# A change to a kernel

A Trainium2 kernel in Tile for eight cores. Each change is traced through the code before it is run; then its result is given, and at the end why.

## The inputs

From the reference program:

~~~python
kernel_name = 'mk_adaln_d1_jaxref_r8_4522d5'
~~~

The reference program's inputs, by name, type and shape, before any split over the cores:

~~~text
L0_attn_x: bfloat16 [4, 512, 128]
L0_attn_Wq: bfloat16 [128, 128]
L0_attn_bq: bfloat16 [128]
L0_attn_Wk: bfloat16 [128, 128]
L0_attn_bk: bfloat16 [128]
L0_attn_Wv: bfloat16 [128, 128]
L0_attn_bv: bfloat16 [128]
L0_attn_Wo: bfloat16 [128, 128]
L0_attn_bo: bfloat16 [128]
L0_attn_gamma: bfloat16 [128]
L0_attn_beta: bfloat16 [128]
L0_ffn_gate_w: bfloat16 [128, 8]
L0_ffn_gate_b: bfloat16 [8]
L0_ffn_w1: bfloat16 [8, 128, 512]
L0_ffn_b1: bfloat16 [8, 512]
L0_ffn_w2: bfloat16 [8, 512, 128]
L0_ffn_b2: bfloat16 [8, 128]
L0_ffn_ln_g: bfloat16 [128]
L0_ffn_ln_b: bfloat16 [128]
L0_c: bfloat16 [4, 128]
L0_wmod: bfloat16 [128, 768]
~~~

## The kernel

This version passes the check below.

~~~python
from itertools import count
import numpy as np
import ml_dtypes
from concourse import mybir
import concourse.bass as bass
import concourse.tile as tile
F = mybir.ActivationFunctionType
A = mybir.AluOpType
ET = mybir.EngineType
BF = mybir.dt.bfloat16
F32 = mybir.dt.float32
GROUPS = [list(range(8))]
EPS = 1e-5
TEMP = 0.9
SCALE = 1.0 / float(np.sqrt(8.0))
NEG = -1.0e37
def input_shard_spec():
    return {
        "L0_attn_x": (("core_a", "core_b"), None, None),
        "L0_c": (("core_a", "core_b"), None),
    }
def _consts():
    p = np.arange(128)
    ident = np.eye(128)
    ones_v = np.zeros((128, 4, 32))
    for v in range(4):
        ones_v[:, v, 8 * v : 8 * v + 8] = 1.0
    qmask = np.zeros((128, 4))
    for v in range(4):
        qmask[:, v] = (p // 8) % 4 == v
    ind = np.zeros((128, 4, 128))
    for c in range(4):
        ind[c::32, c] = 1.0
    return np.concatenate([ident, qmask, ones_v.reshape(128, 128), ind.reshape(128, 512)], axis=1)
def _masks():
    p = np.arange(128)
    kc, kp = p // 64, p % 64
    q = np.arange(64)
    return np.stack([np.where(2 * kp[:, None] + kc[:, None] <= 2 * q[None, :] + par, 0.0, NEG) for par in range(2)])
def kernel(tc, ins, outs):
    nc = tc.nc
    x, out = ins["L0_attn_x"], outs[0]
    w1, w2 = ins["L0_ffn_w1"], ins["L0_ffn_w2"]
    P = 128
    cst_np = _consts().astype(ml_dtypes.bfloat16)
    NCST = cst_np.shape[1]
    cst_d = nc.inline_tensor(cst_np, name="cst")
    msk_d = nc.inline_tensor(_masks().astype(ml_dtypes.bfloat16), name="msk")
    idf_d = nc.inline_tensor(np.eye(128, dtype=np.float32), name="idf")
    with (
        tc.sbuf_pool(name="c", bufs=1) as cp,
        tc.sbuf_pool(name="wk", bufs=2) as wk,
        tc.sbuf_pool(name="big", bufs=3) as bp,
        tc.psum_pool(name="ps", bufs=1) as pp,
        tc.manual_schedule(engines={ET.PE, ET.Activation, ET.DVE, ET.Pool, ET.SP}),
    ):
        spare = []
        def ps_S():
            if spare:
                spare.append(spare.pop(0))
                return spare[-1]
            return pp.tile([P, 1024], F32, name="S", tag="S", bufs=2)
        turn = count()
        def ps_m(shape, dt=F32, name="m"):
            return pp.tile(shape, dt, name=name, tag="ma" if held or next(turn) % 2 else "mb", bufs=1)
        held = []
        def ps_acc(i):
            return held[2 * i] if held else pp.tile([P, 512], F32, name="po", tag=("O", "Sm")[i], bufs=1)
        def sb(shape, dt, name):
            return cp.tile(shape, dt, name=name)
        fin = [sb([P, 128], BF, f"fin{t}") for t in range(2)]
        every = [sb([P, 8, 128], BF, f"every{t}") for t in range(2)]
        xa = sb([P, 2, 256], BF, "xa")
        cst = sb([P, NCST], BF, "cst")
        ccol = sb([P, 1], BF, "ccol")
        bq = sb([P, 1], F32, "bq")
        mask = sb([P, 64], BF, "mask")
        wq, wkk, wv, wo = (sb([P, 128], BF, n) for n in ("wq", "wkk", "wv", "wo"))
        wmod = sb([P, 768], BF, "wmod")
        bv = sb([P, 128], BF, "bv")
        rows = sb([P, 4, 128], BF, "rows")
        bo = sb([1, 128], BF, "bo")
        gwf = sb([P, 8], F32, "gwf")
        gbr = sb([P, 8], F32, "gbr")
        b1t = sb([100, 2, 128], BF, "b1t")
        b2 = sb([P, 128], BF, "b2")
        w1s = sb([P, 8, 512], BF, "w1s")
        w2s = sb([P, 8, 4, 128], BF, "w2s")
        idf = sb([P, 128], F32, "idf")
        xo = sb([P, 2, 128], BF, "xo")
        def rowb(name):
            return ins[name][:].partition_broadcast(P)
        def colv(ap):
            return ap.rearrange("(p o) -> p o", o=1)
        nc.scalar.preload_act_table_set("natural_log_exp_and_others")
        nc.sync.dma_start(out=xa[:], in_=x[0].rearrange("(h p c) d -> p h (c d)", h=2, c=2))
        nc.scalar.dma_start(out=ccol[:], in_=colv(ins["L0_c"][0, :]))
        nc.scalar.dma_start(out=wmod[:], in_=ins["L0_wmod"][:, :])
        nc.scalar.dma_start(out=cst[:, 0:260], in_=cst_d[:, 0:260])
        pid_sp = nc.sync.partition_id()
        par_sp = pid_sp % 2
        nc.sync.dma_start(out=mask[:].unsqueeze(1), in_=msk_d.rearrange("r k q -> k r q")[:, bass.ds(par_sp, 1), :])
        nc.gpsimd.dma_start(out=wkk[:], in_=ins["L0_attn_Wk"][:, :])
        nc.gpsimd.dma_start(out=wq[:], in_=ins["L0_attn_Wq"][:, :])
        nc.gpsimd.dma_start(out=bq[:], in_=colv(ins["L0_attn_bq"][:]))
        nc.gpsimd.dma_start(out=wv[:], in_=ins["L0_attn_Wv"][:, :])
        nc.gpsimd.dma_start(out=bv[:], in_=rowb("L0_attn_bv"))
        nc.sync.dma_start(out=rows[:, 0, :], in_=rowb("L0_attn_gamma"))
        nc.sync.dma_start(out=rows[:, 1, :], in_=rowb("L0_attn_beta"))
        xv = x[0].rearrange("(t p r) d -> p t r d", t=2, r=2)
        nc.sync.dma_start(out=xo[:].unsqueeze(2), in_=xv[:, :, bass.ds(par_sp, 1), :])
        nc.sync.dma_start(out=wo[:], in_=ins["L0_attn_Wo"][:, :])
        nc.sync.dma_start(out=bo[:], in_=ins["L0_attn_bo"][:].rearrange("(o d) -> o d", o=1))
        nc.sync.dma_start(out=w1s[:], in_=w1[:, :, :].rearrange("e d f -> d e f"))
        nc.sync.dma_start(out=cst[0:100, 260:], in_=cst_d[0:100, 260:])
        nc.gpsimd.dma_start(out=gwf[:], in_=ins["L0_ffn_gate_w"][:, :])
        nc.gpsimd.dma_start(out=gbr[:], in_=rowb("L0_ffn_gate_b"))
        ident = cst[:, 0:128]
        qmask = cst[:, 128:132]
        onesv = cst[:, 132:260].rearrange("p (v m) -> p v m", v=4)
        ind = cst[:, 260:772]
        dz = sb([P, 512], BF, "dz")
        nc.vector.memset(dz[:], 0.0)
        epst = sb([P, 1], F32, "epst")
        nc.vector.memset(epst[:], EPS)
        vz = sb([P, 4, 544], BF, "vz")
        nc.vector.memset(vz[:], 0.0)
        onec = sb([P, 128], BF, "onec")
        nc.vector.memset(onec[:], 1.0)
        sel = sb([P, 16, 128], F32, "sel")
        ones = sb([1, 128], BF, "ones")
        nc.vector.memset(ones[:], 1.0)
        zt = [sb([P, 128], BF, f"zt{t}") for t in range(2)]
        mhalf = sb([P, 2], F32, "mhalf")
        nc.vector.memset(mhalf[:], -0.5)
        nc.vector.memset(b1t[:], 0.0)
        nc.vector.memset(b2[:], 0.0)
        b1v = ins["L0_ffn_b1"][:, :].rearrange("(g h) (c p) -> h c g p", h=4, c=4)
        for hh in range(4):
            nc.sync.dma_start(out=b1t[32 * hh : 32 * hh + 4], in_=b1v[hh])
        nc.sync.dma_start(out=idf[:], in_=idf_d[:, :])
        nc.sync.dma_start(out=b2[0:8, :], in_=ins["L0_ffn_b2"][:, :])
        nc.sync.dma_start(out=rows[:, 2, :], in_=rowb("L0_ffn_ln_g"))
        nc.sync.dma_start(out=rows[:, 3, :], in_=rowb("L0_ffn_ln_b"))
        nc.sync.dma_start(out=w2s[:], in_=w2[:, :, :].rearrange("e (c p) d -> p e c d", c=4))
        bcb = sb([P, 2, 4], BF, "bcb")
        nc.sync.dma_start(
            out=bcb[:], in_=ins["L0_ffn_b1"][2:4, :].rearrange("e (c p) -> p e c", c=4), allow_slow_non_contiguous=True
        )
        warm = pp.tile([P, 512], F32, name="warm", tag="O", bufs=1)
        def dummy(n, w=512):
            for _ in range(n):
                nc.tensor.matmul(warm[:, 0:w], dz[:, 0:128], dz[:, 0:w], start=True, stop=True)
        pid_pe = nc.tensor.partition_id()
        par_pe = pid_pe % 2
        dummy(5)
        def ln_stats(src, n, tag):
            st = wk.tile([P, n, 6], F32, name="st" + tag)
            for i in range(n):
                nc.vector.bn_stats(st[:, i, :], src(i))
            return st
        def ln_aggr(st, n, tag):
            mv = wk.tile([P, n, 2], F32, name="mv" + tag)
            for i in range(n):
                nc.vector.bn_aggr(mv[:, i, :], st[:, i, :])
            return mv
        def ln_rows(src, n, tag):
            return ln_aggr(ln_stats(src, n, tag), n, tag)
        def rstd_act(mv, n, tag):
            ln = wk.tile([P, n], F32, name="ln" + tag)
            rs = wk.tile([P, n], F32, name="rs" + tag)
            nc.scalar.activation(ln[:], mv[:, :, 1], F.Ln, bias=epst[:])
            nc.scalar.activation(rs[:], ln[:], F.Exp, scale=-0.5)
            return rs
        def rstd_pool(mv, n, tag):
            rs = wk.tile([P, n], F32, name="rs" + tag)
            ve = wk.tile([P, n], F32, name="ve" + tag)
            nc.vector.tensor_scalar(ve[:], mv[:, :, 1], EPS, None, op0=A.add)
            nc.gpsimd.tensor_tensor(rs[:], ve[:], mhalf[:, 0:n], op=A.pow)
            return rs
        hT = sb([P, 2, 2, 2, 64], BF, "hT")
        kT = sb([P, 2, 2, 128], BF, "kT")
        qT = sb([P, 4, 2, 128], BF, "qT")
        cf = sb([P, 4], F32, "cf")
        silu = sb([P, 1], BF, "silu")
        modc = sb([P, 4], F32, "modc")
        pm = ps_m([P, 4], name="pm")
        sa, ca1, sbc, cb1 = (modc[:, i : i + 1] for i in range(4))
        def xrow(h):
            return lambda i: xa[:, h, 128 * i : 128 * i + 128]
        def z_op(z, h, mv, rs):
            for i in range(2):
                nc.vector.tensor_scalar(z[:, i, :], xrow(h)(i), mv[:, i, 0:1], rs[:, i : i + 1], op0=A.subtract, op1=A.mult)
        nc.scalar.activation(cf[:, 0:1], ccol[:], F.Exp, scale=-1.0)
        st0 = wk.tile([P, 2, 6], F32, name="sta0")
        mv0 = wk.tile([P, 2, 2], F32, name="mva0")
        ln0 = wk.tile([P, 2], F32, name="lna0")
        rs0 = wk.tile([P, 2], F32, name="rsa0")
        for i in range(2):
            nc.vector.bn_stats(st0[:, i, :], xrow(0)(i))
        for i in range(2):
            nc.vector.bn_aggr(mv0[:, i, :], st0[:, i, :])
            nc.scalar.activation(ln0[:, i : i + 1], mv0[:, i, 1:2], F.Ln, bias=epst[:])
        nc.vector.tensor_scalar(cf[:, 1:2], cf[:, 0:1], 1.0, None, op0=A.add)
        for i in range(2):
            nc.scalar.activation(rs0[:, i : i + 1], ln0[:, i : i + 1], F.Exp, scale=-0.5)
        nc.vector.reciprocal(cf[:, 2:3], cf[:, 1:2])
        nc.vector.tensor_tensor(silu[:], ccol[:], cf[:, 2:3], op=A.mult)
        for i, ch in enumerate((0, 1, 3, 4)):
            nc.tensor.matmul(pm[:, i : i + 1], wmod[:, 128 * ch : 128 * ch + 128], silu[:], start=True, stop=True)
        z0 = wk.tile([P, 2, 128], BF, name="z")
        z_op(z0, 0, mv0, rs0)
        qm3 = sb([P, 2], F32, "qm3")
        nc.gpsimd.tensor_copy(qm3[:, 0:1], qmask[:, 3:4])
        nc.gpsimd.tensor_tensor(qm3[:, 1:2], bq[:], qm3[:, 0:1], op=A.mult)
        nc.vector.tensor_copy(modc[:, 0::2], pm[:, 0::2])
        nc.vector.tensor_scalar(modc[:, 1::2], pm[:, 1::2], 1.0, None, op0=A.add)
        def h_half(h, z):
            pt = ps_m([P, 2, 128], BF, name="pt")
            for i in range(2):
                nc.tensor.transpose(pt[:, i, :], z[:, i, :], ident)
            nc.vector.tensor_scalar(
                hT[:, h].rearrange("d j c i -> d c j i"), pt[:].rearrange("d c (j i) -> d c j i", j=2), ca1, sa, op0=A.mult, op1=A.add
            )
        def fill(ap, k, start=True):
            for i in range(k):
                nc.tensor.matmul(ap, dz[:, 0:128], dz[:, 0 : ap.shape[-1]], start=start and i == 0, stop=True, skip_group_check=True)
        pk1 = []
        def k_half(h, eng, k=0):
            pk = ps_m([P, 256], name="pk")
            fill(pk[:], k)
            nc.tensor.matmul(pk[:], wkk[:], hT[:, h].rearrange("d j c i -> d (j c i)"), start=True, stop=True)
            if eng is None:
                pk1.append(pk)
            elif eng == "act":
                nc.scalar.activation(kT[:, h].rearrange("d c p -> d (c p)"), pk[:], F.Copy)
            else:
                nc.vector.tensor_copy(kT[:, h].rearrange("d c p -> d (c p)"), pk[:])
        def q_half(h):
            pq = ps_m([P, 128], name="pq")
            hv = hT[:, h].rearrange("d j c i -> d j (c i)")
            nc.tensor.matmul(pq[:].rearrange("e (j i) -> e j i", j=2), wq[:], hv[:, :, bass.ds(par_pe * 64, 64)], start=True, stop=True)
            nv = 4
            if h == 0:
                nv = 3
                pq2 = warm[:, 0:128]
                nc.tensor.matmul(pq2.rearrange("e (j i) -> e j i", j=2), wq[:], hv[:, :, bass.ds(par_pe * 64, 64)], start=True, stop=True)
                nc.scalar.activation(qT[:, 3, h, :], pq2, F.Identity, bias=qm3[:, 1:2], scale=qm3[:, 0:1])
            nc.vector.scalar_tensor_tensor(
                qT[:, 0:nv, h, :],
                pq[:].unsqueeze(1).to_broadcast([P, nv, 128]),
                bq[:],
                qmask[:, 0:nv].unsqueeze(2).to_broadcast([P, nv, 128]),
                op0=A.add,
                op1=A.mult,
            )
        def v_half(h):
            pv = ps_m([P, 2, 128], name="pv")
            for i in range(2):
                nc.tensor.matmul(pv[:, i, :], hT[:, h, i].rearrange("d c i -> d (c i)"), wv[:], start=True, stop=True)
            for i in range(2):
                dst = vz[:, 2 * h + i, :].rearrange("p (v x) -> p v x", x=136)[:, :, 0:128].rearrange("p v (g m) -> p v g m", g=4)[:, :, :, 0:8]
                nc.vector.tensor_tensor(
                    dst,
                    pv[:, i, :].rearrange("p (g v d) -> p v g d", g=4, v=4),
                    bv[:].rearrange("p (g v d) -> p v g d", g=4, v=4),
                    op=A.add,
                )
        vzm = vz[:, :, 0:512].rearrange("p j (v g m) -> p j v g m", v=4, g=4)
        st1 = wk.tile([P, 2, 6], F32, name="sta1")
        nc.vector.bn_stats(st1[:, 0, :], xrow(1)(0))
        h_half(0, z0)
        dummy(1)
        dummy(1, 256)
        nc.vector.bn_stats(st1[:, 1, :], xrow(1)(1))
        mv1 = ln_aggr(st1, 2, "a1")
        ve1 = wk.tile([P, 2], F32, name="ve1")
        nc.vector.tensor_scalar(ve1[:], mv1[:, :, 1], EPS, None, op0=A.add)
        k_half(0, "act")
        q_half(0)
        steps = [(t, j, gp) for t in range(2) for j in range(2 + 2 * t) for gp in range(2)]
        S_of, P_of, O_of = {}, {}, {}
        def width(t, j):
            return 64 if j == 2 * t + 1 else 128
        after = {8, 9, 10}
        keep = sb([P, 64], BF, "keep")
        nc.gpsimd.tensor_scalar(keep[:], mask[:], -1.0, None, op0=A.is_ge)
        def masked(n):
            t, j, gp = steps[n]
            return j >= 2 * t and (n not in after or spare)
        def alloc_S(n):
            t, j, gp = steps[n]
            w = width(t, j)
            diag = masked(n)
            if n == 2 and not spare:
                Sv = [ps_acc(i)[:, 0:256].rearrange("k (v q) -> k v q", v=4) for i in range(2)]
                for g2 in range(2):
                    nc.tensor.matmul(Sv[g2], ident, mask[:].unsqueeze(1).to_broadcast([P, 4, 64]), start=True, stop=False, skip_group_check=True)
                S_of[n] = Sv
                return
            S = ps_S()
            if w == 128:
                Sv = S[:].rearrange("k (g v q) -> k g v q", g=2, v=4)
            else:
                Sv = S[:].rearrange("k (g x) -> k g x", g=2)[:, :, 0:256].rearrange("k g (v q) -> k g v q", v=4)
            if diag:
                for g2 in range(2):
                    nc.tensor.matmul(
                        Sv[:, g2, :, 0:64], ident, mask[:].unsqueeze(1).to_broadcast([P, 4, 64]), start=True, stop=False, skip_group_check=True
                    )
            S_of[n] = Sv
        def emit_S(n):
            t, j, gp = steps[n]
            w = width(t, j)
            q0 = 128 - w
            diag = masked(n)
            if n not in S_of:
                alloc_S(n)
            Sv = S_of[n]
            for g2 in range(2):
                g = 2 * gp + g2
                lh = kT[32 * g : 32 * g + 32, j // 2, j % 2, :]
                o = Sv[g2] if isinstance(Sv, list) else Sv[:, g2]
                nc.tensor.matmul(o, lh, qT[32 * g : 32 * g + 32, :, t, q0:], start=not diag, stop=True, skip_group_check=True)
        def emit_exp(n):
            t, j, gp = steps[n]
            w = width(t, j)
            pT = bp.tile([P, 2, 4, w], BF, name="pT", tag=f"pT{w}", bufs=6)
            Sv = S_of.pop(n)
            if isinstance(Sv, list):
                for g2 in range(2):
                    nc.scalar.activation(pT[:, g2], Sv[g2], F.Exp, scale=SCALE)
            else:
                nc.scalar.activation(pT[:], Sv, F.Exp, scale=SCALE)
            P_of[n] = pT
            if n in after and not spare:
                part = pT[:, :, :, 0:64].rearrange("k g v q -> k (g v) q")
                nc.vector.tensor_tensor(part, part, keep[:].unsqueeze(1).to_broadcast([P, 8, 64]), op=A.mult)
        def emit_PV(t, j, n, vs=range(4)):
            w = width(t, j)
            q0 = 128 - w
            if j == 0 and 0 in vs:
                O_of[t] = (ps_acc(0), ps_acc(1))
            po, psm = O_of[t]
            pts = [P_of[n - 1], P_of[n]]
            last = j == 2 * t + 1
            for v in vs:
                st = j == 0 and v == 0
                en = last and v == 3
                for g in range(4):
                    nc.tensor.matmul(
                        po[32 * g : 32 * g + 32, q0:128], vzm[:, j, v, g, :], pts[g // 2][:, g % 2, v, :], start=st, stop=en, skip_group_check=True
                    )
                for g in range(4):
                    nc.tensor.matmul(
                        psm[32 * g : 32 * g + 32, q0:128], onesv[:, v, :], pts[g // 2][:, g % 2, v, :], start=st, stop=en, skip_group_check=True
                    )
        G1 = sb([P, 128], F32, "G1")
        B1 = sb([P, 128], F32, "B1")
        G3 = sb([P, 128], F32, "G3")
        B3 = sb([P, 128], F32, "B3")
        xb = sb([P, 2, 128], F32, "xb")
        x1 = sb([P, 2, 128], F32, "x1")
        x1b = sb([P, 2, 128], F32, "x1b")
        pg = sb([P, 2, 8], F32, "pg")
        pgT = sb([P, 2, 128], BF, "pgT")
        acc = [sb([P, 128], F32, f"acc{t}") for t in range(2)]
        accb = [sb([P, 128], F32, f"accb{t}") for t in range(2)]
        sg = sb([P, 2, 128], F32, "sg")
        gg = sb([P, 2, 128], F32, "gg")
        gr = sb([P, 2, 128], F32, "gr")
        silub = sb([P, 128], BF, "silub")
        silo = sb([P, 128], BF, "silo")
        def mod_rows_a():
            nc.gpsimd.tensor_tensor(cf[:, 3:4], ccol[:], cf[:, 2:3], op=A.mult)
            nc.gpsimd.tensor_copy(silub[:], cf[:, 3:4].to_broadcast([P, 128]))
            nc.gpsimd.tensor_tensor(silo[:], cf[:, 3:4].to_broadcast([P, 128]), silub[:], op=A.subtract)
        def mod_rows_b():
            pr = ps_m([P, 2, 128], name="pr")
            for i, ch in enumerate((2, 5)):
                nc.tensor.matmul(pr[:, i, :], silub[:], wmod[:, 128 * ch : 128 * ch + 128], start=True, stop=False)
                nc.tensor.matmul(pr[:, i, :], silo[:], wmod[:, 128 * ch : 128 * ch + 128], start=False, stop=True)
            nc.vector.tensor_copy(gr[:], pr[:])
        def clamp_lo(i):
            nc.gpsimd.tensor_scalar(sg[:, i, :], gr[:, i, :], 0.0, 0.5, op0=A.is_ge, op1=A.subtract)
        def clamp_hi(i):
            g, s_, o = gr[:, i, :], sg[:, i, :], gg[:, i, :]
            nc.gpsimd.tensor_tensor(o, g, s_, op=A.mult)
            nc.gpsimd.tensor_scalar(o, o, 0.125, 4.0, op0=A.max, op1=A.mult)
            if i == 1:
                return
            nc.gpsimd.tensor_tensor(o, o, s_, op=A.mult)
        def mod_rows_c():
            clamp_lo(0)
            clamp_hi(0)
            nc.gpsimd.tensor_tensor(G1[:], gg[:, 0, :], rows[:, 0, :], op=A.mult)
            nc.gpsimd.tensor_tensor(B1[:], gg[:, 0, :], rows[:, 1, :], op=A.mult)
            for t in range(2):
                nc.gpsimd.tensor_tensor(xb[:, t, :], xo[:, t, :], B1[:], op=A.add)
        def mod_rows_d():
            nc.gpsimd.tensor_tensor(gg[:, 1, :], gg[:, 1, :], sg[:, 1, :], op=A.mult)
            nc.gpsimd.tensor_tensor(G3[:], gg[:, 1, :], rows[:, 2, :], op=A.mult)
            nc.gpsimd.tensor_tensor(B3[:], gg[:, 1, :], rows[:, 3, :], op=A.mult)
        rr = [sb([P, 128], F32, f"rr{t}") for t in range(2)]
        py_of, oT_of = {}, {}
        def norm(t, first=False):
            po, psm = O_of[t]
            oT_of[t] = wk.tile([P, 128], BF, name="oT")
            if t == 0:
                po_s, sm_s = wk.tile([P, 128], F32, name="po_s"), wk.tile([P, 128], F32, name="sm_s")
                nc.vector.tensor_copy(sm_s[:], psm[:, 0:128])
                nc.vector.tensor_copy(po_s[:], po[:, 0:128])
                if first:
                    nc.vector.tensor_copy(kT[:, 1].rearrange("d c p -> d (c p)"), pk1[0][:])
                nc.vector.reciprocal(rr[t][:], sm_s[:])
                po = po_s
            else:
                po_s, lns = wk.tile([P, 128], F32, name="po_s"), wk.tile([P, 128], F32, name="lns")
                nc.vector.tensor_copy(po_s[:], po[:, 0:128])
                nc.scalar.activation(lns[:], psm[:, 0:128], F.Ln, scale=2.0**-64)
                nc.scalar.activation(rr[t][:], lns[:], F.Exp, scale=-1.0)
                yield
                nc.vector.scalar_tensor_tensor(oT_of[t][:], po_s[:], 2.0**-64, rr[t][:], op0=A.mult, op1=A.mult)
                return
            nc.vector.tensor_tensor(oT_of[t][:], po[:, 0:128], rr[t][:], op=A.mult)
        lgs = [sb([P, 8], F32, f"lg{t}") for t in range(2)]
        nbs = [sb([P, 1], F32, f"nb{t}") for t in range(2)]
        def post(t, first=False):
            yield from norm(t, first)
            yield
            py = ps_m([P, 128], name="py")
            nc.tensor.matmul(py[:], ones[:], bo[:], start=True, stop=False, skip_group_check=True)
            yield
            nc.tensor.matmul(py[:], oT_of[t][:], wo[:], start=False, stop=True, skip_group_check=True)
            yield
            mv = ln_rows(lambda i: py[:], 1, "y")
            rs = rstd_pool(mv, 1, "y")
            ty = wk.tile([P, 128], F32, name="ty")
            nc.vector.scalar_tensor_tensor(ty[:], py[:], mv[:, 0, 0:1], G1[:], op0=A.subtract, op1=A.mult)
            yield
            nc.vector.scalar_tensor_tensor(x1[:, t, :], ty[:], rs[:], xb[:, t, :], op0=A.mult, op1=A.add)
            yield
            st = ln_stats(lambda i: x1[:, t, :], 1, "x")
            yield
            mv = ln_aggr(st, 1, "x")
            rs = rstd_pool(mv, 1, "x")
            yield
            z2 = wk.tile([P, 128], F32, name="z2")
            nc.vector.tensor_scalar(z2[:], x1[:, t, :], mv[:, 0, 0:1], rs[:], op0=A.subtract, op1=A.mult)
            yield
            pz = ps_m([P, 128], name="pz")
            nc.tensor.transpose(pz[:], z2[:], idf[:])
            yield
            nc.vector.tensor_scalar(zt[t][:], pz[:], cb1, sbc, op0=A.mult, op1=A.add)
            yield
            h2 = wk.tile([P, 128], F32, name="h2")
            nc.vector.tensor_scalar(h2[:], pz[:], cb1, sbc, op0=A.mult, op1=A.add)
            yield
            pl = ps_m([P, 8], name="pl")
            nc.tensor.matmul(pl[:], h2[:], gwf[:], start=True, stop=True)
            yield
            lg, nb = lgs[t], nbs[t]
            nc.vector.tensor_tensor(lg[:], pl[:], gbr[:], op=A.add)
            top = wk.tile([P, 8], F32, name="top")
            nc.vector.max(top[:], lg[:])
            th = wk.tile([P, 8], F32, name="th")
            yield
            nc.vector.tensor_scalar(nb[:], top[:, 0:1], top[:, 1:2], -0.5 / TEMP, op0=A.add, op1=A.mult)
            nc.scalar.activation(th[:], lg[:], F.Tanh, bias=nb[:], scale=1.0 / TEMP)
            yield
            nc.vector.tensor_scalar(th[:], th[:], 0.5, 0.5, op0=A.mult, op1=A.add)
            nc.vector.scalar_tensor_tensor(pg[:, t, :], lg[:], top[:, 1:2], th[:], op0=A.is_ge, op1=A.mult)
            yield
            ppg = ps_m([8, 128], name="ppg")[:] if t else held[1][0:8, 256:384]
            nc.tensor.transpose(ppg, pg[:, t, :], idf[:])
            yield
            nc.vector.tensor_copy(pgT[0:8, t, :], ppg)
            yield
            pb = ps_m([P, 128], name="pb")
            nc.tensor.matmul(pb[:], pgT[:, t, :], b2[:], start=True, stop=True)
            yield
            if t == 0:
                yb = wk.tile([P, 128], F32, name="yb")
                nc.scalar.activation(yb[:], pb[:], F.Copy)
                yield
                nc.gpsimd.tensor_tensor(accb[t][:], yb[:], accb[t][:], op=A.add)
            else:
                nc.scalar.activation(accb[t][:], pb[:], F.Copy)
        H_of, G_of, Y_of, T_of, apart = {}, {}, {}, {}, {}
        late = {(1, 1)}
        bcol = sb([P, 2, 4], F32, "bcol")
        def bias_cols():
            nc.gpsimd.tensor_copy(bcol[:], bcb[:])
        def bias(t, ep, halves=None, which=(0, 1)):
            if which == (1,):
                halves = H_of[t, ep]
            elif halves is None:
                S = ps_S()
                halves = [S[:, 0:512], S[:, 512:1024]]
                T_of[t, ep] = S
            H_of[t, ep] = halves
            if (t, ep) in late:
                return
            for e2 in which:
                r0 = 32 * (2 * (ep % 2) + e2)
                nc.tensor.matmul(halves[e2], b1t[r0 : r0 + 4, ep // 2, :], ind[r0 : r0 + 4, :], start=True, stop=False, skip_group_check=True)
        def main(t, ep, which=(0, 1)):
            for e2 in which:
                e = 2 * ep + e2
                for c in range(4):
                    o = H_of[t, ep][e2][:, 128 * c : 128 * c + 128]
                    nc.tensor.matmul(o, w1s[:, e, 128 * c : 128 * c + 128], zt[t][:], start=(t, ep) in late, stop=True, skip_group_check=True)
        def ffn1(t, ep):
            bias(t, ep)
            main(t, ep)
        def gelu(t, ep):
            G = bp.tile([P, 2, 4, 128], BF, name="G", tag="G", bufs=8)
            halves = H_of.pop((t, ep))
            if (t, ep) in late:
                for e2 in range(2):
                    for c in range(4):
                        b = bcol[:, e2, c : c + 1]
                        nc.scalar.activation(G[:, e2, c, :], halves[e2][:, 128 * c : 128 * c + 128], F.Gelu, bias=b)
            elif (t, ep) == (1, 3) or (t, ep) not in T_of:
                for e2 in range(2):
                    nc.scalar.activation(G[:, e2].rearrange("f c q -> f (c q)"), halves[e2], F.Gelu)
            else:
                nc.scalar.activation(G[:].rearrange("f e c q -> f (e c q)"), T_of[t, ep][:], F.Gelu)
            G_of[t, ep] = G
        def ffn2(t, ep, which=(0, 1)):
            G = G_of[t, ep]
            if (t, ep) in apart:
                pf = [b[:, 0:128] for b in apart[t, ep]]
            else:
                b = held[(1, 0, 2, 1, 0)[4 * t + ep]]
                pf = [b[:, 0:128], b[:, 128:256]]
            Y_of[t, ep] = pf
            for e2 in which:
                e = 2 * ep + e2
                for c in range(4):
                    nc.tensor.matmul(pf[e2], G[:, e2, c, :], w2s[:, e, c, :], start=c == 0, stop=c == 3)
        def combine(t, ep, which=(0, 1)):
            pf = Y_of[t, ep]
            for e2 in which:
                e = 2 * ep + e2
                o = (acc, accb)[e % 2][t]
                if e == 0 or e == 1 and t == 0:
                    nc.vector.tensor_scalar(o[:], pf[e2], pg[:, t, e : e + 1], None, op0=A.mult)
                else:
                    nc.vector.scalar_tensor_tensor(o[:], pf[e2], pg[:, t, e : e + 1], o[:], op0=A.mult, op1=A.add)
        def merge(t, eng):
            eng.tensor_tensor(acc[t][:], accb[t][:], acc[t][:], op=A.add)
        tf0 = sb([P, 128], F32, "tf0")
        def finish_steps(t):
            st = ln_stats(lambda i: acc[t][:], 1, "f")
            yield
            mv = ln_aggr(st, 1, "f")
            tf = tf0 if t == 0 else wk.tile([P, 128], F32, name="tf")
            if t:
                rs = rstd_act(mv, 1, "f")
                nc.vector.scalar_tensor_tensor(tf[:], acc[t][:], mv[:, 0, 0:1], G3[:], op0=A.subtract, op1=A.mult)
                yield
                nc.vector.scalar_tensor_tensor(fin[t][:], tf[:], rs[:], x1b[:, t, :], op0=A.mult, op1=A.add)
                return
            rs = rstd_pool(mv, 1, "f")
            yield
            nc.gpsimd.tensor_scalar(tf[:], acc[t][:], mv[:, 0, 0:1], rs[:], op0=A.subtract, op1=A.mult)
        def finish(t):
            for _ in finish_steps(t):
                pass
        ov = out[:, :, :].rearrange("b (t p r) d -> t p b (r d)", t=2, r=2)
        def gather():
            with tc.collective(replica_groups=GROUPS, shared_outs=[e[:] for e in every], sems=2) as cc:
                nc.gpsimd.tensor_tensor(tf0[:], tf0[:], G3[:], op=A.mult)
                nc.gpsimd.tensor_tensor(fin[0][:], tf0[:], x1b[:, 0, :], op=A.add)
                for t in range(2):
                    cc.remote_dma_broadcast_einops(every[t][:], fin[t][:], remote_sem=cc.sems[t], repeat="R p f -> S p R f")
                for t in range(2):
                    cc.wait_inc(cc.sems[t], 16, acquire=[every[t][:]])
            for t in range(2):
                nc.sync.dma_start(out=ov[t], in_=every[t][:].rearrange("p (b r) d -> p b (r d)", b=4))
        okt = [sb([P, 2, 128], BF, f"ok{t}") for t in range(2)]
        flag = sb([1, 1], mybir.dt.int32, "flag")
        def check_rows(t, c0=0, c1=128):
            rsc = 2.0**64 if t else 1.0
            nc.gpsimd.tensor_scalar(okt[t][:, 0, c0:c1], rr[t][:, c0:c1], 1e-30 * rsc, None, op0=A.is_ge)
            nc.gpsimd.tensor_scalar(okt[t][:, 1, c0:c1], rr[t][:, c0:c1], 1e12 * rsc, None, op0=A.is_le)
        def check_sum():
            pc = held[1][:, 384:512]
            for i in range(4):
                nc.tensor.matmul(pc, onec[:], okt[i // 2][:, i % 2, :], start=i == 0, stop=i == 3)
            yield
            nc.vector.tensor_reduce(flag[:], pc[0:1, :], axis=mybir.AxisListType.X, op=A.min)
        def exact_attention(t):
            mx = cp.tile([P, 16], F32, name="mx", tag="mx", bufs=1)
            nc.vector.memset(mx[:], NEG)
            own = [n for n in range(len(steps)) if steps[n][0] == t]
            for n in own:
                _, j, gp = steps[n]
                w = width(t, j)
                emit_S(n)
                Sv = S_of.pop(n)
                sc = cp.tile([P, 2, 4, 128], F32, name="sc", tag="sc", bufs=1)
                if w < 128:
                    nc.vector.memset(sc[:], NEG)
                nc.vector.tensor_copy(sc[:, :, :, 128 - w :], Sv)
                for g2 in range(2):
                    pq = ps_m([P, 4, 128], name="pq")
                    for v in range(4):
                        nc.tensor.transpose(pq[:, v, :], sc[:, g2, v, :], idf[:])
                    m4 = wk.tile([P, 4], F32, name="m4")
                    nc.vector.tensor_reduce(m4[:], pq[:], axis=mybir.AxisListType.X, op=A.max)
                    mh = mx[:, 8 * gp + 4 * g2 : 8 * gp + 4 * g2 + 4]
                    nc.vector.tensor_tensor(mh, mh, m4[:], op=A.max)
            nc.vector.tensor_scalar(mx[:], mx[:], -1.0, None, op0=A.mult)
            pq = ps_m([16, 128], name="pq")
            nc.tensor.transpose(pq[:], mx[:], idf[:])
            mxT = cp.tile([P, 128], F32, name="mxT", tag="mxT", bufs=1)
            nc.vector.memset(mxT[:], 0.0)
            nc.vector.tensor_copy(mxT[0:16, :], pq[:])
            for n in own:
                _, j, gp = steps[n]
                q0 = 128 - width(t, j)
                emit_S(n)
                for i in range(8):
                    h = 8 * gp + i
                    nc.tensor.matmul(
                        S_of[n][:, i // 4, i % 4, :], sel[:, h, :], mxT[:, q0:], start=False, stop=True, skip_group_check=True
                    )
                emit_exp(n)
                if gp == 1:
                    emit_PV(t, j, n)
        gens = {}
        def adv(t, k=1):
            if t not in gens:
                gens[t] = post(t)
            for _ in range(k):
                next(gens[t], None)
        def x1b_op(t):
            nc.gpsimd.tensor_tensor(x1b[:, t, :], x1[:, t, :], B3[:], op=A.add)
        rs1 = wk.tile([P, 2], F32, name="rs1")
        nc.gpsimd.tensor_tensor(rs1[:], ve1[:], mhalf[:], op=A.pow)
        mod_rows_a()
        nc.gpsimd.remote_dma_hostgen_rebase()
        nc.gpsimd.memset(pgT[:], 0.0)
        alloc_S(0)
        emit_S(0)
        alloc_S(1)
        z1 = wk.tile([P, 2, 128], BF, name="z")
        z_op(z1, 1, mv1, rs1)
        v_half(0)
        h_half(1, z1)
        emit_S(1)
        def step(n):
            emit_exp(n)
            if n + 2 < len(steps):
                emit_S(n + 2)
        def more(k):
            pw = ps_m([P, 512], name="pw")
            fill(pw[:], k)
        emit_exp(0)
        emit_S(2)
        q_half(1)
        emit_S(3)
        mod_rows_b()
        emit_exp(1)
        emit_exp(2)
        emit_S(4)
        emit_PV(0, 0, 1)
        mod_rows_c()
        step(3)
        emit_PV(0, 1, 3)
        k_half(1, None)
        step(4)
        gens[0] = post(0, True)
        adv(0)
        v_half(1)
        step(5)
        emit_PV(1, 0, 5)
        step(6)
        clamp_lo(1)
        adv(0, 2)
        adv(0)
        clamp_hi(1)
        step(7)
        emit_PV(1, 1, 7)
        step(8)
        adv(0, 2)
        more(1)
        more(1)
        step(9)
        adv(0)
        mod_rows_d()
        emit_exp(10)
        adv(0)
        emit_PV(1, 2, 9)
        emit_exp(11)
        emit_PV(1, 3, 11)
        adv(0)
        adv(1)
        adv(0)
        check_rows(0)
        adv(1)
        adv(0)
        nc.scalar.preload_act_table_set("gelu_and_others")
        adv(1)
        bias(0, 0)
        bias(0, 1)
        oo, so = ps_acc(0), ps_acc(1)
        bias(0, 2, [oo[:], so[:]])
        adv(1)
        main(0, 0)
        adv(0)
        gelu(0, 0)
        main(0, 1)
        adv(1)
        check_rows(1)
        adv(0)
        gelu(0, 1)
        main(0, 2)
        adv(1)
        adv(0)
        adv(1, 2)
        adv(0)
        x1b_op(0)
        held.extend([oo, pp.tile([P, 512], F32, name="pfm", tag="mb", bufs=1), so])
        ffn2(0, 0)
        cs = check_sum()
        next(cs)
        gelu(0, 2)
        bias_cols()
        bias(0, 3)
        bias(1, 0)
        main(0, 3)
        gelu(0, 3)
        adv(1)
        adv(1)
        next(cs, None)
        ffn2(0, 1, (0,))
        adv(0)
        ffn2(0, 1, (1,))
        adv(1)
        adv(1)
        adv(0)
        combine(0, 0)
        flag_v = nc.values_load(flag[0:1, 0:1], engines=(ET.PE, ET.Activation, ET.DVE, ET.Pool, ET.SP), min_val=0, max_val=512)
        spare.extend([T_of[0, 3], T_of[1, 0]])
        def ffn_tail(fast):
            gelu(1, 0)
            adv(1)
            adv(1)
            bias(1, 1)
            main(1, 1)
            if fast:
                adv(0)
            adv(1)
            if fast:
                adv(0)
                combine(0, 1)
                adv(0)
            gelu(1, 1)
            x1b_op(1)
            adv(1)
            if fast:
                ffn2(0, 2)
                combine(0, 2)
            bias(1, 2)
            main(1, 2)
            adv(1)
            if fast:
                ffn2(0, 3)
            adv(1)
            adv(1)
            ffn2(1, 0)
            adv(1)
            gelu(1, 2)
            bias(1, 3)
            main(1, 3)
            gelu(1, 3)
            last = iter(())
            if fast:
                combine(0, 3)
                merge(0, nc.gpsimd)
                last = finish_steps(0)
            combine(1, 0)
            next(last, None)
            next(last, None)
            next(last, None)
            nc.scalar.preload_act_table_set("natural_log_exp_and_others")
            apart.update({(1, 1): [held[2], held[1]], (1, 2): [T_of[1, 2], ps_m([P, 512], name="pf")], (1, 3): [held[0], held[2]]})
            for ep in (1, 2, 3):
                for e2 in range(2):
                    ffn2(1, ep, (e2,))
                    combine(1, ep, (e2,))
            merge(1, nc.vector)
            finish(1)
        with tc.If(flag_v >= 512, preferred_fallthrough_block=True) as cmp:
            main(1, 0)
            ffn_tail(True)
        with cmp.Else():
            nc.scalar.preload_act_table_set("natural_log_exp_and_others")
            nc.vector.memset(sel[:], 0.0)
            for h in range(16):
                nc.vector.tensor_copy(sel[0:16, h, :], idf[0:16, h : h + 1].to_broadcast([16, 128]))
            for t in range(2):
                exact_attention(t)
                gens[t] = post(t)
                adv(t, 11 + t)
                x1b_op(t)
                if t == 0:
                    nc.scalar.preload_act_table_set("gelu_and_others")
                    adv(0, 4)
                    for ep in range(4):
                        ffn1(0, ep)
                        gelu(0, ep)
                        ffn2(0, ep)
                        combine(0, ep)
                    adv(0, 11)
                    merge(0, nc.vector)
                    finish(0)
                    nc.scalar.preload_act_table_set("natural_log_exp_and_others")
            nc.scalar.preload_act_table_set("gelu_and_others")
            ffn1(1, 0)
            ffn_tail(False)
        gather()
~~~

## The check

Each version is built for the chip and then run in the instruction-level simulator with its race detector on. The run must end, and the outputs must be finite and agree with the reference within bounds. A version can fail by a data race, a semaphore race, a deadlock, NaN or inf, wrong values, a read of memory that it has not written, or a refusal by the build. The simulator fills memory that was never written with NaN and refuses most reads of bytes that still belong to an earlier tile. Tile gives a tile its slot at its first write; tiles of one tag take their slots in the order in which the code first writes them, while other ready work may be reordered; a deadlock over slots is found when the kernel is built.

## Change 1, to the kernel above

~~~diff
--- before.py
+++ after.py
@@ -288,6 +288,7 @@
         def masked(n):
             t, j, gp = steps[n]
             return j >= 2 * t and (n not in after or spare)
+        wide = []
         def alloc_S(n):
             t, j, gp = steps[n]
             w = width(t, j)
@@ -298,11 +299,15 @@
                     nc.tensor.matmul(Sv[g2], ident, mask[:].unsqueeze(1).to_broadcast([P, 4, 64]), start=True, stop=False, skip_group_check=True)
                 S_of[n] = Sv
                 return
-            S = ps_S()
+            shared = n == 11 and not spare
+            S = wide.pop() if shared else ps_S()
+            if n == 10 and not spare:
+                wide.append(S)
+            c0 = 256 if shared else 0
             if w == 128:
                 Sv = S[:].rearrange("k (g v q) -> k g v q", g=2, v=4)
             else:
-                Sv = S[:].rearrange("k (g x) -> k g x", g=2)[:, :, 0:256].rearrange("k g (v q) -> k g v q", v=4)
+                Sv = S[:].rearrange("k (g x) -> k g x", g=2)[:, :, c0 : c0 + 256].rearrange("k g (v q) -> k g v q", v=4)
             if diag:
                 for g2 in range(2):
                     nc.tensor.matmul(
@@ -685,10 +690,10 @@
         step(7)
         emit_PV(1, 1, 7)
         step(8)
+        emit_S(11)
         adv(0, 2)
         more(1)
-        more(1)
-        step(9)
+        emit_exp(9)
         adv(0)
         mod_rows_d()
         emit_exp(10)
~~~

### Trace

1. The diff, hunk by hunk.
 - Hunk 1 adds an empty Python list `wide` beside `alloc_S`.
 - Hunk 2: for n == 10 without `spare`, the S tile is saved in `wide`. For n == 11 without `spare`, that tile is popped in place of a new `ps_S()`, and the view starts at column `c0 = 256` of each half.
 - Hunk 3: `emit_S(11)` moves directly behind `step(8)`, one of the two `more(1)` calls goes, and `step(9)` becomes `emit_exp(9)`. This touches PSUM tag S (bufs=2) and, through `turn`, the choice between tags ma and mb.

2. Indices. `steps` has 4 entries for t=0 and 8 for t=1: n=8,9 are (1,2,gp), n=10,11 are (1,3,gp). `width(1,3)` is 64. `step(8)` runs `emit_exp(8)` and `emit_S(10)`; the old `step(9)` ran `emit_exp(9)` and `emit_S(11)`. Is any S emitted twice or lost? S(11) is now emitted once by the new line, and `emit_exp(10)` and `emit_exp(11)` follow unchanged. `wide` is filled at 10 and popped at 11, so the pop never meets an empty list. In the Else branch `spare` is non-empty, so `shared` is false and `c0` is 0. Closed.

3. Addresses. S is [128,1024] F32, 4096 bytes per partition, two banks. `"k (g x) -> k g x", g=2` gives x=512, one bank per g. n=10 takes columns 0:256 of each bank and n=11 takes 256:512. With v=4, q=64 that is exactly 256 columns, so nothing overlaps or runs over the tile.

4. Written-bits. `masked(10)` is false, since 10 is in `after` and `spare` is empty, so S(10) is one matmul per bank with `start=True, stop=True`. `masked(11)` is true: the mask matmul goes out with start=True into columns 256:512, then the score matmul with start=False. Can the second start damage S(10)? By the Trainium skill's PSUM page, `first_mm` clears bits over the bank, not data, and S(10) adds nothing more, so its values stay. Can the score for 11 overwrite its mask? In bank 0 the order is row tile 0 (n=10, start), mask (start), score (start=False); bank 1 is the same. No start falls between the mask and the score of the same bank, so the score adds onto the mask. Values hold.

5. Row tiles. S(10) uses partitions 0:32 and 32:64 of `kT` (g=0,1); S(11) uses 64:96 and 96:128 (g=2,3). Now one bank of the shared tile receives row tile 0 and later row tile 2. The PSUM page warns that writes from different row tiles into one bank can collide. The PE stream is: row 0 to bank 0, row 1 to bank 1, mask to bank 0, mask to bank 1, row 2 to bank 0, row 3 to bank 1. The mask matmul has `ident` with all 128 rows as its stationary operand, so it occupies every row group and stands between the two row tiles. The skill's TensorE page says matmuls start and finish in program order. Two different row tiles are therefore never adjacent in one bank.

6. ACT against PE. `emit_exp(10)` reads the banks that S(11) writes. Could ACT read columns 0:256 while PE writes 256:512? `emit_S(11)` stands before `emit_exp(10)` in the code, both on one tile, and Tile serialises same-bank accesses of two engines within a tensor. So exp(10) waits for S(11), and no later PE write reaches this tile. `emit_exp(9)` reads another tile. The collision is closed.

7. Operands of the earlier S(11). It reads `kT[:, 1, 1]` and `qT[:, :, 1, 64:]`. `kT[:, 1]` is copied in `norm` under `first`, run by the first `adv(0)` after `step(4)`; `q_half(1)` precedes `emit_S(3)`. Both stand ahead of `step(8)`, and the same buffers already serve S(8) and S(10). Written before read.

8. Slots of tag S. S(10) needs the slot of tile 8, released by exp(8), which is emitted before it. S(11) needs no slot. The next new tile is `bias(0, 0)`, which takes tile 9's slot after exp(9); `bias(0, 1)` takes the shared tile's slot after exp(10) and exp(11). All these exps come earlier in the code, and PE waits on nothing behind itself. Ahead of the If, pT64 still has four tiles against bufs=6, and pT128 keeps its order. No cycle.

9. Parity of `turn`. Does the missing `ps_m` turn any wait around? Counting from 0 (even mb, odd ma): pm 0, pt 1, pk 2, pq 3, pv 4, pt 5, pq 6, pr 7, pk1 8, pv 9, py(0) 10 in mb, `more` 11 in ma. Before the change: second `more` 12 mb, pz(0) 13 ma, py(1) 14 mb, pl(0) 15 ma. Now: pz(0) 12 mb, py(1) 13 ma, pl(0) 14 mb.
 - pz(0) follows py(0) in mb, whose last reader, the `ty` operation, was emitted before `step(7)`.
 - py(1) follows the unread `pw` in ma.
 - pl(0) follows pz(0) in mb; `zt` and `h2` have both read pz and stand earlier.

10. The end of that alternation. `pfm` takes mb explicitly. Its predecessor is now pl(0), last read by `lg`, in the `adv(0)` after `check_rows(1)` and ahead of `held.extend`. From there every `ps_m` is ma; the first, pz(1), follows py(1), whose `ty` read is already emitted. Each pair ends its reads before its successor's first write, so the swapped tags make neither a deadlock nor a stale read.

11. The removed `more(1)` only multiplied `dz` zeros into an unread tile. No value depended on it, and its waits belonged to its own slot.

12. Weighing. The riskiest new access is the start=True mask matmul of n=11 into the banks that hold S(10)'s unread scores. It is closed by the clear touching bits only, by S(10) being complete, and by exp(10) coming after S(11) on the same tile. The row-tile mix is split by the full-array mask matmul, and the parity shift leaves every slot's order sound. The forecast is a pass; the remaining doubt is in how strictly a detector views two row tiles in one bank.

Verdict before the run: it passes the check (chance of passing: 90 in 100).

### Result

The version failed with a data race.

~~~text
concourse.bass_interp.WorkerRaceCondition: Worker process crashed during simulation: 1 (exit code 1), 2 (exit code 1), 3 (exit code 1), 4 (exit code 1), 5 (exit code 1), 6 (exit code 1), 7 (exit code 1), 8 (exit code 1)
Worker 1 raised bass_rust.PsumBankConflict: PSUM bank conflict (core 0): PE WRITE(S_537) and the earlier PE WRITE(S_537) both use PSUM bank 5, partitions 0-31, and nothing orders them: the earlier instruction is PE instruction #374 and engine PE is only synchronized with PE instructions through #300. PSUM collision: two Tensor Engine matmuls from different row tiles (stationary operands at SBUF partitions 0 and 64, tiling mode 32x128) write the same PSUM bank quadrant (partitions 0-127 and 0-127) without ordering. The PE array runs different row tiles of one tiling mode concurrently; on trn2 t [cut]
Prior Instruction I-538 :  PE Matmult wait:S[Activation_88]>=17 out=[dt.float32@S_537_set:[[1024, 128], [1, 256]]] in=[dt.bfloat16@qT_193_set+192:[[1024, 32], [256, 4], [1, 64]], dt.bfloat16@kT_192_set+384:[[512, 32], [1, 128]]] start_tensor_calc=True stop_tensor_calc=True tile_size=(32, 128) tile_position=(0, 0) ldweights=False  layer=timed_kernel
Current Instruction I-542 :  PE Matmult out=[dt.float32@S_537_set+256:[[1024, 128], [1, 256]]] in=[dt.bfloat16@qT_193_set+65728:[[1024, 32], [256, 4], [1, 64]], dt.bfloat16@kT_192_set+33152:[[512, 32], [1, 128]]] start_tensor_calc=False stop_tensor_calc=True tile_size=(32, 128) tile_position=(64, 0) ldweights=False  layer=timed_kernel
Prior Instruction Traceback:
File "kernel.py", line 692, in kernel
step(8)
File "kernel.py", line 662, in step
emit_S(n + 2)
File "kernel.py", line 329, in emit_S
nc.tensor.matmul(o, lh, qT[32 * g : 32 * g + 32, :, t, q0:], start=not diag, stop=True, skip_group_check=True)
~~~

## Trying a fix

The message names two PE writes into S_537, bank 5: I-538 from row tile 0 (`start_tensor_calc=True`, column 0) and I-542 from row tile 64 (column 256, start False). In the code these are `emit_S(10)` with g=0 and `emit_S(11)` with g=2; g=1 and g=3 meet likewise in the other bank. The mask matmuls between them are PE instructions too and make PE wait for nothing: it is synchronized only through #300, while the earlier write is #374. `S = wide.pop() if shared else ps_S()` set this off. A repair must make PE wait, before S(11), for S(10), for example through another engine that has waited for S(10). A DVE copy from S(10)'s columns into column 256 of both banks does so and keeps the sharing and the early call. No other printed place shares `wide`.

~~~diff
--- before.py
+++ after.py
@@ -305,4 +305,7 @@
                 wide.append(S)
             c0 = 256 if shared else 0
+            if shared:
+                Sg = S[:].rearrange("k (g x) -> k g x", g=2)
+                nc.vector.tensor_copy(Sg[:, :, 256:257], Sg[:, :, 0:1])
             if w == 128:
                 Sv = S[:].rearrange("k (g v q) -> k g v q", g=2, v=4)
~~~

The copy reads both S(10) results, so DVE waits for both row tiles. Each mask matmul then overwrites column 256 of its bank with start=True, so PE waits for the copy before S(11). Column 0 is written on all partitions, and exp(10) never reads column 256. DVE's earlier work needs nothing behind this point, so no cycle is visible. The remaining risk is a second fault behind the first, such as the shifted ma and mb order, whose reads all precede their successors. Chance of passing: 88 in 100.

The patched version passed the check.

The run confirms that the copy orders the two score groups for the detector; the patched version was not run on a chip. The patch cures the fault: PE waits for DVE, and DVE has waited for both S(10) matmuls. The shared tile and the early `emit_S(11)` stay. Given up is the free run of PE from S(10) into the mask matmuls, which now wait for DVE's queue too. The try's "A repair must make PE wait" is too strict: keeping the two row tiles in different banks, as a tile of its own for n=11 did, also removes the fault, at the price of the sharing.

## Why change 1 failed

The rule comes from the message and the Trainium skill's PSUM page: different row tiles of one tiling mode must not write the same bank and quadrant without synchronization. Disjoint columns do not help, and queue order is not that synchronization.

Before change 1, `ps_S()` gave n=11 its own tile, in the slot freed by exp(9). Each bank of a tile then received one row tile, and reuse of the slot waited on Activation.

The skill's page reports error 1004 or silently wrong sums for such writes on trn2. Whether a chip would meet it with a full-array matmul in between was not run.

The trace in hindsight. Step 5 went wrong. It found the exact pair, cited the warning, then closed it with "Two different row tiles are therefore never adjacent in one bank." That a full-array matmul in between orders them was assumed; the rule asks for synchronization, not non-adjacency. "Matmuls start and finish in program order" does not exclude overlap: the same TensorE page has row tiles running concurrently.

The printed code showed no operation of another engine between `S_of[10]` and `S_of[11]` that PE had to wait for, and both views came from one tile, so Tile gives the PE writes queue order only. The copy in the patched version supplies such an operation.

Step 12 repeated the false closing while naming the residual doubt, and it ranked the mask matmul of n=11 as the riskiest access; the row-tile mix was. Steps 3 and 4 hold, but disjoint columns and sound written-bits do not settle a collision, which goes by bank and quadrant.

To carry over. When a change lets two groups of matmuls write one PSUM bank, list the stationary start partitions of every matmul into each quadrant of that bank; where they differ in one tiling mode, look for a wait or drain that covers the earlier write, and do not count an intervening full-array matmul as one.
